# A change to a kernel

A Trainium2 kernel in raw Bass. Each change is traced through the code before it is run; then its result is given, and at the end why.

## The inputs

From the reference program:

~~~python
kernel_name = 'mk_vit_tower_cls_d1_tok_img1024_r4_28602a'
~~~

The reference program's inputs, by name, type and shape:

~~~text
x: float32 [8, 512, 256, 4]
cls_tok: float32 [1, 1, 256]
L0_tok_weight: float32 [256, 4]
L0_tok_weighted_sum: float32 [256, 256]
L0_attn_WQ: float32 [256, 256]
L0_attn_WK: float32 [256, 256]
L0_attn_WV: float32 [256, 256]
L0_attn_WO: float32 [256, 256]
L0_ffn_router_w: float32 [256, 8]
L0_ffn_router_b: float32 [8]
L0_ffn_w1: float32 [8, 256, 64]
L0_ffn_w2: float32 [8, 64, 1024]
L0_ffn_lin2_w: float32 [1024, 256]
L0_ffn_lin2_b: float32 [256]
~~~

## The kernel

This version passes the check below. Parts that the changes do not touch are left out, as marked.

~~~python
from contextlib import ExitStack
import concourse.bass as bass
from concourse import mybir
ALU = mybir.AluOpType
ACT = mybir.ActivationFunctionType
AX_X = mybir.AxisListType.X
F32 = mybir.dt.float32
BF16 = mybir.dt.bfloat16
P = 128
B, S, IN, DD = 8, 512, 256, 4
D, NH, DK = 256, 16, 16
NE, RK, F = 8, 64, 1024
NT = S // P
KX = IN * DD // P
HT = D // P
NC = NE * RK // P
NF = F // P
CHUNKS = 4 * NT
EPS = 1e-5
MASKED = -1e30
Q_PART = (0, 0, 1, 1, 0, 2)
K_PART = (0, 1, 0, 1, 2, 0)
STACK = DK * len(Q_PART)
MAX_UNITS = [(qt, h, n) for qt, n in ((0, 4), (1, 2), (2, 1), (3, 1)) for h in range(0, NH, n)]
EXP_UNITS = [[(j, 1) for j in range(4)], [(j, 1) for j in range(4)], [(0, 2), (2, 2)], [(0, 4)]]
# ... lines 26 to 56 stand in the diff
    [("ws", 0), ("ws", 1), ("wt",), ("wrep",)] + [("wtok", k) for k in range(KX)]
    + [("czt", 0), ("czt", 1), ("ck",), ("cv",)]
# ... lines 59 to 68 left out
def wait(eng, sem, value):
    if isinstance(value, int) and value <= 0:
        return
    eng.wait_ge(sem, value)
def first(b):
    return isinstance(b, int) and b == 0
# ... lines 75 to 80 left out
def units_of(c):
    n = S_EXP + sum(len(EXP_UNITS[k % NT]) for k in range(c))
    return [(n + i, j, w) for i, (j, w) in enumerate(EXP_UNITS[c % NT])]
class Steps:
    def __init__(self, eng, sem):
        self.eng, self.sem, self.base, self.n = eng, sem, 0, 0
# ... lines 87 to 96 left out
def build(nc, x, cls_tok, weight, wsum, WQ, WK, WV, WO, rw, rb, w1, w2, lw, lb, out):
    ctx = ExitStack()
    with ctx:
        def sb(name, shape, dt=F32):
            return ctx.enter_context(nc.sbuf_tensor(name, shape, dt))
        def sem(name):
            return ctx.enter_context(nc.semaphore(name))
        bank = [ctx.enter_context(nc.psum_tensor(f"bank{i}", [P, 512], F32)) for i in range(8)]
        scratch = nc.dram_tensor("qk_parts", (3, 4 * P, S), BF16, kind="Internal").ap()
        ident = sb("ident", [P, P])
        identb = sb("identb", [P, P], BF16)
        maskq = sb("maskq", [P, P], BF16)
        maskk = sb("maskk", [P, P], BF16)
# ... lines 110 to 116 stand in the diff
        wT = sb("wT", [DD, D])
        wtok = sb("wtok", [P, KX, D])
        wq = sb("wq", [P, HT, 2 * D])
# ... lines 120 to 126 stand in the diff
        bias = sb("bias", [P, D])
        vcls = sb("vcls", [P, NH, DK + 1])
        kc = sb("kc", [P, HT])
        kblk = sb("kblk", [P, HT, NH])
        xin = sb("xin", [P, 2, IN * DD])
        xT = sb("xT", [P, 4, 4 * P])
        hn = sb("hn", [P, NT, D])
        hc = sb("hc", [P, NT, D])
        x1 = sb("x1", [P, NT, D])
        x1b = sb("x1b", [P, NT, D])
        z = sb("z", [P, NT, D])
        zT = sb("zT", [P, HT, S])
        aT = sb("aT", [P, HT, S])
        stats = sb("stats", [P, NT, 6])
# ... lines 141 to 147 stand in the diff
        va = sb("va", [P, NT, NH, 2 * DK])
        cs = sb("cs", [P, NT, NH])
# ... lines 150 to 152 left out
        mT = sb("mT", [P, S], BF16)
# ... lines 154 to 156 left out
        ot = sb("ot", [P, 2, S])
# ... lines 158 to 161 left out
        lmax = sb("lmax", [P, NT])
# ... lines 163 to 167 left out
        tm = sb("tm", [P, 2, NE * RK])
        tT = sb("tT", [P, NC, S])
# ... lines 170 to 174 left out
        rest = tm
# ... lines 176 to 179 left out
        tok_w, attn_w, cls_in, ffn_in, ffn_w, last_bias = (
            sem(n) for n in ("tok_w", "attn_w", "cls_in", "ffn_in", "ffn_w", "last_bias"))
        x_full = [sem(f"x_full{i}") for i in range(2)]
        consts = sem("consts")
        dve_step = sem("dve_step")
        identb_ready, stack_set, va_set = sem("identb_ready"), sem("stack_set"), sem("va_set")
        kblk_ready, vcls_ready = sem("kblk_ready"), sem("vcls_ready")
# ... lines 187 to 193 stand in the diff
        qs_max = sem("qs_max")
        pv_used = sem("pv_used")
        pv_full, ot_ready = sem("pv_full"), sem("ot_ready")
        num_ready, at_ready = sem("num_ready"), sem("at_ready")
        x1b_ready = sem("x1b_ready")
# ... lines 199 to 201 left out
        def d_at(part, name, b):
            n = OFFSET[part][name]
            i, k = n % SLOTS, n // SLOTS
            return bank[5 + i], d_full[i], d_free[i], k if part == "pro" else b * (BODY_USES // SLOTS) + k
# ... lines 206 to 208 left out
        def written(eng, part, name, b):
            ps, full, free, k = d_at(part, name, b)
            eng.wait_ge(full, k + 1)
            return ps, free
        def taken(eng, part, name, b):
            ps, full, free, k = d_at(part, name, b)
            eng.wait_ge(free, k + 1)
        def scored(eng, n, b):
            ps, full, free, k = s_at(n, b)
            eng.wait_ge(full, k + 1)
            return ps, free
        def score_taken(eng, n, b):
            ps, full, free, k = s_at(n, b)
# ... lines 222 to 224 left out
        def _(sp):
            def load_x(b, t):
                if t >= 2:
                    written(sp, brought_up(b)[0], ("xt", t - 2, 1), brought_up(b)[1])
                elif not first(b):
                    written(sp, brought_up(b - 1)[0], ("xt", t + 2, 1), brought_up(b - 1)[1])
# ... lines 231 to 238 stand in the diff
                sp.wait_ge(scr_w, 3 * 16 * b + 48)
                for j in range(len(Q_PART)):
# ... lines 241 to 250 left out
            sp.dma_start(hc[:, 0, :], cls_tok[0].broadcast_to([P, D])).then_inc(cls_in, 16)
            load_x(0, 0)
            load_x(0, 1)
            sp.dma_start(wq[:, :, 0:D], WQ.rearrange("(k p) n -> p k n", p=P)).then_inc(attn_w, 16)
            sp.dma_start(wq[:, :, D:2 * D], WK.rearrange("(k p) n -> p k n", p=P)).then_inc(attn_w, 16)
# ... lines 256 to 262 stand in the diff
            sp.dma_start(bias[:, :], lb.rearrange("(a n) -> a n", a=1).broadcast_to([P, D])).then_inc(last_bias, 16)
            load_x(0, 2)
            load_x(0, 3)
            sp.dma_start(w2_sb[:, :, :], w2.rearrange("e r f -> (e r) f").rearrange("(c p) f -> p c f", p=P)).then_inc(ffn_w, 16)
            sp.dma_start(lw_sb[:, :, :], lw.rearrange("(c p) n -> p c n", p=P)).then_inc(ffn_w, 16)
# ... lines 268 to 288 left out
        def _(pool):
            G = nc.gpsimd
            step = Steps(pool, consts)
            step(G.memset(ident[:, :], 0.0))
# ... lines 293 to 299 stand in the diff
                                 pattern=[[P, 4], [1, P]], channel_multiplier=-4))
            step(G.affine_select(out=spread[:, :, :], in_=spread[:, :, :], compare_op=ALU.is_ge, fill=0.0, base=3,
# ... lines 302 to 323 left out
            step(G.affine_select(out=sel, in_=sel, compare_op=ALU.not_equal, fill=-1.0, base=-NH,
                            pattern=[[-1, NH]], channel_multiplier=1))
            assert step.n == CONSTS
# ... lines 327 to 335 stand in the diff
            def cls_values(b):
                pool.wait_ge(pcls_ready, b + 1)
                if first(b):
                    pool.wait_ge(vcls_ready, 2)
                wait(pool, num_ready, 4 * b)
# ... lines 341 to 344 left out
            def add_bias(part, b, j, tiles):
                taken(pool, part, ("wo", tiles - 1), b)
                wait(pool, out_stored, 16 * j)
                if first(j):
                    pool.wait_ge(last_bias, 16)
                G.tensor_tensor(x1b[:, 0:tiles, :], x1[:, 0:tiles, :],
                                bias[:, :].rearrange("p (a d) -> p a d", a=1).broadcast_to([P, tiles, D]),
# ... lines 352 to 367 stand in the diff
                turn("body", b)
            turn("last", B - 1, False)
        @block.scalar
        def _(act):
            A = nc.scalar
# ... lines 373 to 400 stand in the diff
                        wait(act, lin_full, b)
                    else:
                        act.wait_ge(g_used, (NF - 1) * b + f - 2)
                    ps, free = written(act, part, ("w2", f), b)
                    A.activation(g[:, f % 3, 0:n], ps[:, 0:n], ACT.Gelu).then_inc(free, 1)
            def exps(b, c):
                q, kt = (c - 2) // NT, (c - 2) % NT
                if kt == NT - 1:
                    wait(act, pv_full, 4 * b + q + 1)
                else:
                    wait(act, pv_used, (CHUNKS - 4) * b + (NT - 1) * q + kt + 1)
                n = S - P * (c % NT)
                for u, j, w in units_of(c):
# ... lines 414 to 423 stand in the diff
                A.activation(hc[:, :, :], hn[:, :, :], ACT.Copy).then_inc(hc_ready, 1)
            def turn(part, b, n, new=True):
                copy_h(b)
                gelus(part, b, n)
                act.wait_ge(cs_ready, b + 1)
                wait(act, ocls_ready, b)
# ... lines 430 to 450 stand in the diff
                turn("body", b, S)
            turn("last", B - 1, S, False)
            gelus("end", B, S)
        @block.vector
# ... lines 455 to 466 stand in the diff
                V.tensor_tensor(dif, even[:, :, 1], odd[:, :, 1], ALU.subtract)
                step(V.tensor_tensor(var, even[:, :, 2], odd[:, :, 2], ALU.add))
                V.tensor_scalar(mean, mean, 0.5, None, ALU.mult)
# ... lines 470 to 491 stand in the diff
                ps, free = written(dve, part, ("bt", q), b)
                group = ps[:, :].rearrange("p (t h d) -> p t h d", t=NT, h=4)
                wait(dve, at_ready, 4 * b + q)
                V.tensor_tensor(num[:, :, :, :], group[:, :, :, 0:DK + 1], ocls[:, :, 4 * q:4 * q + 4, :], ALU.add).then_inc(free, 1)
                taken(dve, part, ("bt", q), b)
                V.reciprocal(rden[:, :, :], num[:, :, :, DK]).then_inc(num_ready, 1)
                dve.wait_ge(num_ready, 4 * b + q + 1)
                o = at[:, :, 4 * DK * q:4 * DK * (q + 1)].rearrange("p t (h d) -> p t h d", h=4)
                r = rden[:, :, :].rearrange("p t (h a) -> p t h a", a=1).broadcast_to([P, NT, 4, DK])
                V.tensor_tensor(o, num[:, :, :, 0:DK], r, ALU.mult).then_inc(at_ready, 1)
            def router(part, b, j, tiles):
                ps, free = written(dve, part, ("rt",), b)
                logits = ps[:, 0:tiles * NE].rearrange("p (t e) -> p t e", e=NE)
# ... lines 505 to 512 stand in the diff
                step(V.tensor_tensor(own_lg, own_lg, over_experts(lsum), ALU.mult))
                shape = [P, tiles, NE, NE]
# ... lines 515 to 522 left out
                step(V.tensor_reduce(rank[:, 0:tiles, :], gt, AX_X, ALU.add))
# ... lines 524 to 550 stand in the diff
            def finish(b, tiles):
                dve.wait_ge(lin_full, b + 1)
                dve.wait_ge(x1b_ready, b + 1)
                for t in range(tiles):
                    V.tensor_tensor(x1b[:, t, :], bank[3 + t // 2][:, D * (t % 2):D * (t % 2 + 1)], x1b[:, t, :], ALU.add).then_inc(out_ready, 1)
            def maxima(b):
                ps, free = scored(dve, S_CLS, b)
                wait(dve, pcls_ready, b)
                V.tensor_copy(cs[:, :, :], ps[:, 0:NT * NH].rearrange("p (t h) -> p t h", h=NH)).then_inc(free, 1)
                for i, (qt, h, w) in enumerate(MAX_UNITS):
                    n = P * (qt + 1)
                    ps, free = scored(dve, S_MAX + i, b)
# ... lines 563 to 568 left out
                V.tensor_tensor(lo, top[:, :, :], hi, ALU.subtract).then_inc(mhl_ready, 1)
                dve.wait_ge(mhl_ready, b + 1)
                step(V.tensor_tensor(msum[:, :, :], hi, lo, ALU.add))
                V.tensor_tensor(cs[:, :, :], cs[:, :, :], msum[:, :, :], ALU.subtract).then_inc(cs_ready, 1)
            def max_rows(b):
# ... lines 574 to 595 stand in the diff
            V.memset(vcls[:, :, DK:DK + 1], 1.0).then_inc(vcls_ready, 1)
            V.tensor_copy(ks[STACK:P, :, :], select[STACK:P, :].rearrange("p (h a) -> p h a", a=1).broadcast_to([P - STACK, NH, S])).then_inc(stack_set, 1)
            taken(dve, "pro", ("wrep",), 0)
            for k in range(KX):
                ps, free = written(dve, "pro", ("wtok", k), 0)
# ... lines 601 to 604 left out
            ins.then_inc(kblk_ready, 1)
# ... lines 606 to 613 stand in the diff
            per = step.n - before
# ... lines 615 to 621 left out
        def _(pe):
            T = nc.tensor
            def d_bank(part, name, b):
                ps, full, free, k = d_at(part, name, b)
                wait(pe, free, k)
                return ps, full
            def s_bank(n, b):
                ps, full, free, k = s_at(n, b)
                wait(pe, free, k)
                return ps, full
            def transpose_tiles(part, name, b, src, tiles):
                for ht in range(HT):
                    ps, full = d_bank(part, (name, ht), b)
# ... lines 635 to 656 stand in the diff
                    ins = T.matmul(ps[:, 0:width], lhs(k), rhs(k), start=(k == 0), stop=(k == HT - 1))
                ins.then_inc(full, 1)
            def qk_tile(part, b, j):
                project(part, ("qk", j), b, lambda k: wq[:, k, j * P:(j + 1) * P], lambda k: zT[:, k, :], S)
            def back(part, b, q):
                pe.wait_ge(ot_ready, 4 * b + q + 1)
                ps, full = d_bank(part, ("bt", q), b)
                for t in range(NT):
                    ins = T.transpose(ps[:, t * P:(t + 1) * P], ot[:, q % 2, t * P:(t + 1) * P], ident[:, :])
                ins.then_inc(full, 1)
# ... lines 667 to 696 stand in the diff
                ps, full = d_bank(part, ("rt",), b)
# ... lines 698 to 717 stand in the diff
                    if first(b):
# ... lines 719 to 734 stand in the diff
                taken(pe, part, ("qk", 1), turn_)
                if first(b):
# ... lines 737 to 743 stand in the diff
                qt, h0, w = MAX_UNITS[i]
                n = P * (qt + 1)
                ps, full = s_bank(S_MAX + i, b)
                if i == 0:
                    pe.wait_ge(scr_r, 2 * len(Q_PART) * 16 * (b + 1))
                for j in range(w):
                    T.matmul(ps[:, j * n:(j + 1) * n], qs[0:STACK, h0 + j, qt * P:(qt + 1) * P], ks[0:STACK, h0 + j, 0:n],
                             start=True, stop=False, skip_group_check=True)
                    ins = T.matmul(ps[:, (j + 1) * n - P:(j + 1) * n], identb[:, :], maskq[:, :],
                                   start=False, stop=True, skip_group_check=True)
                ins.then_inc(full, 1)
            def turn_maxima(b):
                pe.wait_ge(mhl_ready, b + 1)
                ps, full = s_bank(S_MT, b)
                for t in range(NT):
                    ins = T.matmul(ps[STACK:P, t * P:(t + 1) * P], mhl[:, t, :], identb[:, :], start=True, stop=True)
                ins.then_inc(full, 1)
            def exp_unit(b, c, u, j, w):
                kt, n = c % NT, S - P * (c % NT)
                ps, full = s_bank(u, b)
                for i in range(w):
                    h = 4 * (c // NT) + j + i
                    T.matmul(ps[:, i * n:(i + 1) * n], ks[:, h, kt * P:(kt + 1) * P], qs[:, h, kt * P:S],
                             start=True, stop=False, skip_group_check=True)
                    ins = T.matmul(ps[:, i * n:i * n + P], identb[:, :], maskk[:, :], start=False, stop=True, skip_group_check=True)
                ins.then_inc(full, 1)
            def values(b, c):
                q, kt = c // NT, c % NT
                n = S - P * kt
                for u, _, _ in units_of(c):
                    score_taken(pe, u, b)
                if kt == 0:
                    if q < 2:
                        pe.wait_ge(out_ready, 4 * b + 1)
                    else:
                        pe.wait_ge(ot_ready, 4 * b + q - 1)
                for j in range(4):
# ... lines 781 to 815 stand in the diff
            pe.wait_ge(tok_w, 32)
# ... lines 817 to 833 left out
            transpose_tiles("pro", "czt", 0, z, 1)
# ... lines 835 to 842 left out
            project("pro", ("cv",), 0, lambda k: zT[:, k, 0:P], lambda k: wv[:, k, :], D)
# ... lines 844 to 851 stand in the diff
            with pe.Fori(1, B - 1) as b:
# ... lines 853 to 861 left out
def kernel(**inputs):
# ... lines 863 to 867 left out
    for name in INPUTS:
# ... lines 869 to 872 left out
        args.append(nc.dram_tensor("in_" + name, a.shape, mybir.dt.from_np(a.dtype), kind="ExternalInput").ap())
    args.append(nc.dram_tensor("out_h", (B, S + 1, D), F32, kind="ExternalOutput").ap())
# ... lines 875 to 877 left out
~~~

## The check

Each version is built for the chip and then run in the instruction-level simulator with its race detector on. The run must end, and the outputs must be finite and agree with the reference within bounds. A version can fail by a data race, a semaphore race, a deadlock, NaN or inf, wrong values, a read of memory that it has not written, or a refusal by the build. The simulator fills memory that was never written with NaN and refuses most reads of bytes that still belong to an earlier tile.

## Change 1, to the kernel above

~~~diff
--- before.py
+++ after.py
@@ -26,31 +26,31 @@
 N_EXP = 4 * sum(len(u) for u in EXP_UNITS)
 S_CLS, S_MAX, S_MT, S_EXP = 0, 1, 1 + len(MAX_UNITS), 2 + len(MAX_UNITS)
 S_USES = S_EXP + N_EXP
-MAX_FROM, MAX_PER_F = 2, 8
+MAX_FROM = 1
 SLOTS = 3
-CONSTS = 21
+CONSTS = 20
 def tok_uses(t):
     return [("xt", t, 0), ("xt", t, 1), ("tok", t)]
-def ffn_in_uses(tiles):
-    out = [("w1", 0)]
-    for t in range(tiles):
-        out += ([("w1", t + 1)] if t + 1 < tiles else []) + [("tt", t)]
-    return out
 def tail_uses(new, tiles):
-    out = [("zt1", 0), ("zt1", 1)] if new else []
+    def filler(*uses):
+        return list(uses) if new else []
+    out = filler(("zt1", 0), ("zt1", 1), ("qk", 0))
     out += [("bt", 3)] if tiles == NT else []
-    out += [("att", 0), ("att", 1)]
-    out += [("qk", 0), ("qk", 1)] if new else []
+    out += filler(("qk", 1)) + [("att", 0), ("att", 1)] + filler(("qk", 2))
     out += [("wo", t) for t in range(tiles)]
-    out += [("qk", 2), ("qk", 3)] + [("v", t) for t in range(NT)] if new else []
-    return out + [("zt2", 0), ("zt2", 1), ("rt",)] + ffn_in_uses(tiles)
+    out += filler(("qk", 3), ("v", 0), ("v", 1)) + [("zt2", 0), ("zt2", 1)] + filler(("v", 2)) + [("rt",)]
+    if tiles < NT:
+        return out + [("w1", 0), ("tt", 0)] + filler(("v", 3))
+    return out + [("w1", 0), ("w1", 1), ("w1", 2), ("tt", 0), ("w1", 3), ("tt", 1), ("tt", 2)] + filler(("v", 3)) + [("tt", 3)]
 def attention_uses(new):
-    out = []
-    for c in range(CHUNKS):
-        if new and c % 4 == 1:
-            out += tok_uses(c // 4)
-        if c % 4 == 2 and c > 4:
-            out.append(("bt", c // 4 - 1))
+    out = [("xt", 0, 0), ("xt", 0, 1)] if new else []
+    for q in range(4):
+        if new:
+            out.append(("tok", q))
+        if q:
+            out.append(("bt", q - 1))
+        if new and q + 1 < NT:
+            out += [("xt", q + 1, 0), ("xt", q + 1, 1)]
     return out
 W2_USES = [("w2", f) for f in range(NF)]
 PRO_ORDER = (
@@ -110,7 +110,6 @@
         spread4 = sb("spread4", [DD, P])
         headmask = sb("headmask", [P, HT, NH])
         lower = sb("lower", [P, NE, NE])
-        onerow = sb("onerow", [1, P])
         minus_half = sb("minus_half", [P, NT])
         select = sb("select", [P, NH], BF16)
         w_sb = sb("w_sb", [P, HT, DD])
@@ -120,7 +119,7 @@
         wv = sb("wv", [P, HT, D])
         wo = sb("wo", [P, HT, D])
         rw_sb = sb("rw_sb", [P, HT, NE])
-        rb_sb = sb("rb_sb", [1, NE])
+        rb_sb = sb("rb_sb", [P, NE])
         w1_sb = sb("w1_sb", [P, HT, NE * RK])
         w2_sb = sb("w2_sb", [P, NC, F])
         lw_sb = sb("lw_sb", [P, NF, D])
@@ -141,7 +140,7 @@
         mv = sb("mv", [P, 3, NT])
         veps = sb("veps", [P, NT])
         rstd = sb("rstd", [P, NT])
-        qk = sb("qk", [P, 4, S])
+        qT = sb("qT", [P, HT, S])
         parts = sb("parts", [P, 3, 4, S], BF16)
         qs = sb("qs", [P, NH, S], BF16)
         ks = sb("ks", [P, NH, S], BF16)
@@ -187,7 +186,7 @@
         hc_ready = sem("hc_ready")
         var_ready, rstd_ready = sem("var_ready"), sem("rstd_ready")
         z_ready = sem("z_ready")
-        part_ready, third_ready = sem("part_ready"), sem("third_ready")
+        first_ready, second_ready, third_ready = sem("first_ready"), sem("second_ready"), sem("third_ready")
         scr_w, scr_r = sem("scr_w"), sem("scr_r")
         mhl_ready, cs_ready, pcls_ready, ocls_ready = (
             sem(n) for n in ("mhl_ready", "cs_ready", "pcls_ready", "ocls_ready"))
@@ -231,8 +230,8 @@
                 sp.dma_start(xin[:, t % 2, :], x[b, t * P:(t + 1) * P, :]).then_inc(x_full[t % 2], 16)
             def stack(b):
                 wait(sp, scr_r, 2 * len(Q_PART) * 16 * b)
-                for p, (ready, count) in enumerate(((part_ready, 8 * b + 7), (part_ready, 8 * b + 8), (third_ready, 4 * b + 4))):
-                    sp.wait_ge(ready, count)
+                for p, ready in enumerate((first_ready, second_ready, third_ready)):
+                    sp.wait_ge(ready, 4 * b + 4)
                     sp.dma_start(scratch[p].rearrange("(a r) t -> r a t", r=P), parts[:, p, :, :]).then_inc(scr_w, 16)
                 if not first(b):
                     scored(sp, S_USES - 1, b - 1)
@@ -256,7 +255,7 @@
             sp.dma_start(wv[:, :, :], WV.rearrange("(k p) n -> p k n", p=P)).then_inc(attn_w, 16)
             sp.dma_start(wo[:, :, :], WO.rearrange("(k p) n -> p k n", p=P)).then_inc(attn_w, 16)
             sp.dma_start(rw_sb[:, :, :], rw.rearrange("(k p) n -> p k n", p=P)).then_inc(ffn_in, 16)
-            sp.dma_start(rb_sb[:, :], rb.rearrange("(a n) -> a n", a=1)).then_inc(ffn_in, 16)
+            sp.dma_start(rb_sb[:, :], rb.rearrange("(a n) -> a n", a=1).broadcast_to([P, NE])).then_inc(ffn_in, 16)
             for k in range(HT):
                 sp.dma_start(w1_sb[:, k, :].rearrange("p (e r) -> p e r", r=RK),
                              w1[:, k * P:(k + 1) * P, :].rearrange("e p r -> p e r")).then_inc(ffn_in, 16)
@@ -293,7 +292,6 @@
             step(G.affine_select(out=ident[:, :], in_=ident[:, :], compare_op=ALU.not_equal, fill=1.0, base=0,
                             pattern=[[-1, P]], channel_multiplier=1))
             step(G.memset(minus_half[:, :], -0.5))
-            step(G.memset(onerow[:, :], 1.0))
             step(G.memset(spread[:, :, :], 1.0))
             step(G.memset(spread4[:, :], 0.0))
             step(G.affine_select(out=spread[:, :, :], in_=spread[:, :, :], compare_op=ALU.is_ge, fill=0.0, base=0,
@@ -327,9 +325,9 @@
             def rsqrt(n, tiles):
                 pool.wait_ge(var_ready, n + 1)
                 G.tensor_tensor(rstd[:, 0:tiles], veps[:, 0:tiles], minus_half[:, 0:tiles], ALU.pow).then_inc(rstd_ready, 1)
-            def third_parts(b):
-                for j in range(4):
-                    pool.wait_ge(part_ready, 8 * b + 2 * j + 2)
+            def third_parts(b, tiles):
+                for j in tiles:
+                    pool.wait_ge(second_ready, 4 * b + j + 1)
                     if j == 0:
                         wait(pool, scr_w, 48 * b)
                     G.tensor_tensor(parts[:, 2, j, :], rest[:, j % 2, :], parts[:, 1, j, :], ALU.subtract).then_inc(third_ready, 1)
@@ -352,16 +350,18 @@
                                 ALU.add).then_inc(x1b_ready, 1)
             rsqrt(0, 1)
             rsqrt(1, NT)
+            third_parts(0, (0, 1))
             rsqrt(2, 1)
-            third_parts(0)
+            third_parts(0, (2, 3))
             add_bias("pro", 0, 0, 1)
             def turn(part, b, new=True):
                 cls_values(b)
                 if new:
                     rsqrt(2 * b + 3, NT)
+                    third_parts(b + 1, (0, 1))
                 rsqrt(2 * b + 4 if new else 2 * b + 3, NT)
                 if new:
-                    third_parts(b + 1)
+                    third_parts(b + 1, (2, 3))
                 add_bias(part, b, b + 1, NT)
             turn("body", 0)
             with pool.Fori(1, B - 1) as b:
@@ -373,28 +373,41 @@
             def copy(part, name, b, dst, src):
                 ps, free = written(act, part, name, b)
                 A.activation(dst, src(ps), ACT.Copy).then_inc(free, 1)
-            def tok(part, b, t):
-                copy(part, ("xt", t, 0), b, xT[:, 2 * (t % 2), :], lambda ps: ps[:, :])
-                copy(part, ("tok", t), b, hn[:, t, :], lambda ps: ps[:, 0:D])
-            def transposed(part, name, b, dst, tiles):
-                for ht in range(HT):
-                    copy(part, (name, ht), b, dst[:, ht, 0:tiles * P], lambda ps: ps[:, 0:tiles * P])
-            def tail(part, b, j, new, tiles):
-                if new:
-                    transposed(part, "zt1", b, zT, NT)
-                transposed(part, "att", b, aT, tiles)
-                if new:
-                    for i in range(4):
-                        copy(part, ("qk", i), b, qk[:, i, :], lambda ps: ps[:, :])
+            def first_part(part, b, nb, i):
+                if i == 0:
+                    wait(act, scr_w, 48 * nb)
+                ps, free = written(act, part, ("qk", i), b)
+                if i < HT:
+                    A.activation(qT[:, i, :], ps[:, :], ACT.Copy)
+                A.activation(parts[:, 0, i, :], ps[:, :], ACT.Copy).then_inc(first_ready, 1)
+            def v_tile(part, b, t):
+                copy(part, ("v", t), b, va[:, t, :, 0:DK], lambda ps: ps[:, 0:D].rearrange("p (h d) -> p h d", d=DK))
+            def tT_tile(part, b, t):
+                copy(part, ("tt", t), b, tT[:, :, t * P:(t + 1) * P], lambda ps: ps[:, :].rearrange("p (c n) -> p c n", c=NC))
+            def tail(part, b, nb, new, tiles):
+                if new:
+                    copy(part, ("zt1", 0), b, zT[:, 0, :], lambda ps: ps[:, :])
+                    first_part(part, b, nb, 0)
+                    first_part(part, b, nb, 1)
+                copy(part, ("att", 0), b, aT[:, 0, 0:tiles * P], lambda ps: ps[:, 0:tiles * P])
+                if new:
+                    first_part(part, b, nb, 2)
+                    first_part(part, b, nb, 3)
                     if part == "pro":
                         act.wait_ge(va_set, 1)
-                    for t in range(NT):
-                        copy(part, ("v", t), b, va[:, t, :, 0:DK], lambda ps: ps[:, 0:D].rearrange("p (h d) -> p h d", d=DK))
-                transposed(part, "zt2", b, zT, tiles)
+                    v_tile(part, b, 0)
+                    v_tile(part, b, 1)
+                copy(part, ("zt2", 0), b, aT[:, 0, 0:tiles * P], lambda ps: ps[:, 0:tiles * P])
+                if new:
+                    v_tile(part, b, 2)
                 taken(act, part, ("rt",), b)
                 A.activation(lg[:, 0:tiles, :], lg[:, 0:tiles, :], ACT.Exp).then_inc(lexp, 1)
-                for t in range(tiles):
-                    copy(part, ("tt", t), b, tT[:, :, t * P:(t + 1) * P], lambda ps: ps[:, :].rearrange("p (c n) -> p c n", c=NC))
+                for t in range(min(tiles, NT - 1)):
+                    tT_tile(part, b, t)
+                if new:
+                    v_tile(part, b, 3)
+                if tiles == NT:
+                    tT_tile(part, b, NT - 1)
             def gelus(part, b, n):
                 for f in range(NF):
                     if f < 3:
@@ -414,10 +427,6 @@
                     ps, free = scored(act, u, b)
                     A.activation(pt[:, c % 2, j:j + w, 0:n], ps[:, 0:w * n].rearrange("p (h n) -> p h n", h=w),
                                  ACT.Exp, scale=DK ** -0.5).then_inc(free, 1)
-            def take_group(b, q):
-                act.wait_ge(pv_full, 4 * b + q + 1)
-                wait(act, num_ready, 4 * b + q - 1)
-                A.activation(ot[:, q % 2, :], bank[3 + q % 2][:, :], ACT.Copy).then_inc(ot_ready, 1)
             def copy_h(b):
                 part, turn_ = tail_of(b)
                 taken(act, part, ("wo", 0 if first(b) else NT - 1), turn_)
@@ -430,21 +439,15 @@
                 A.activation(pcls[:, :, :], cs[:, :, :], ACT.Exp, scale=DK ** -0.5).then_inc(pcls_ready, 1)
                 for c in range(CHUNKS):
                     exps(b, c)
-                    if new and c % 4 == 1:
-                        tok(part, b, c // 4)
-                    if c % 4 == 0 and c:
-                        take_group(b, c // 4 - 1)
-                take_group(b, 3)
                 tail(part, b, b + 1, new, NT)
             for i in range(HT):
                 copy("pro", ("ws", i), 0, wsT[:, i, :], lambda ps: ps[:, 0:D])
             copy("pro", ("wt",), 0, wT[:, :], lambda ps: ps[0:DD, 0:D])
             copy("pro", ("wrep",), 0, wrep, lambda ps: ps[:, 0:D])
-            transposed("pro", "czt", 0, zT, 1)
+            for ht in range(HT):
+                copy("pro", ("czt", ht), 0, zT[:, ht, 0:P], lambda ps: ps[:, 0:P])
             copy("pro", ("ck",), 0, kc[:, :], lambda ps: ps[:, 0:HT * P].rearrange("p (a n) -> p a n", n=P)[:, :, 0])
             copy("pro", ("cv",), 0, vcls[:, :, 0:DK], lambda ps: ps[:, 0:D].rearrange("p (h d) -> p h d", d=DK))
-            for t in range(NT):
-                tok("pro", 0, t)
             tail("pro", 0, 0, True, 1)
             turn("body", 0, P)
             with act.Fori(1, B - 1) as b:
@@ -455,12 +458,7 @@
         def _(dve):
             V = nc.vector
             step = Steps(dve, dve_step)
-            def layer_norm(n, src, tiles, arrived=None):
-                for t in range(tiles):
-                    if arrived:
-                        arrived(t)
-                    ins = V.bn_stats(stats[:, t, :], src[:, t, :])
-                step(ins)
+            def layer_norm(n, src, tiles, meanwhile=None):
                 even, odd = stats[:, 0:tiles, 0:3], stats[:, 0:tiles, 3:6]
                 mean, dif, var = mv[:, 0, 0:tiles], mv[:, 1, 0:tiles], mv[:, 2, 0:tiles]
                 V.tensor_tensor(mean, even[:, :, 1], odd[:, :, 1], ALU.add)
@@ -470,22 +468,33 @@
                 V.tensor_scalar(var, var, 1.0 / D, EPS, ALU.mult, ALU.add)
                 step(V.scalar_tensor_tensor(out=dif, in0=dif, scalar=0.25, in1=dif, op0=ALU.mult, op1=ALU.mult))
                 V.tensor_tensor(veps[:, 0:tiles], var, dif, ALU.add).then_inc(var_ready, 1)
+                if meanwhile:
+                    meanwhile()
                 dve.wait_ge(rstd_ready, n + 1)
                 for t in range(tiles):
                     ins = V.tensor_scalar(z[:, t, :], src[:, t, :], mv[:, 0, t:t + 1], rstd[:, t:t + 1], ALU.subtract, ALU.mult)
                 ins.then_inc(z_ready, 1)
-            def tok(part, b, t):
-                ps, free = written(dve, part, ("xt", t, 1), b)
-                V.tensor_copy(xT[:, 2 * (t % 2) + 1, :], ps[:, :]).then_inc(free, 1)
+            def copy(part, name, b, dst, src):
+                ps, free = written(dve, part, name, b)
+                V.tensor_copy(dst, src(ps)).then_inc(free, 1)
+            def take_x(part, b, t, half):
+                copy(part, ("xt", t, half), b, xT[:, 2 * (t % 2) + half, :], lambda ps: ps[:, :])
+            def take_h(part, b, t):
+                if part != "pro" and t == 0:
+                    dve.wait_ge(hc_ready, b + 1)
+                copy(part, ("tok", t), b, hn[:, t, :], lambda ps: ps[:, 0:D])
+                taken(dve, part, ("tok", t), b)
+                step(V.bn_stats(stats[:, t, :], hn[:, t, :]))
             def split(part, b, nb, j):
+                dve.wait_ge(first_ready, 4 * nb + j + 1)
+                wait(dve, third_ready, 4 * nb + j - 1)
+                ps, free = written(dve, part, ("qk", j), b)
+                V.tensor_tensor(rest[:, j % 2, :], ps[:, :], parts[:, 0, j, :], ALU.subtract).then_inc(free, 1)
                 taken(dve, part, ("qk", j), b)
-                if j == 0:
-                    wait(dve, scr_w, 48 * nb)
-                V.tensor_copy(parts[:, 0, j, :], qk[:, j, :]).then_inc(part_ready, 1)
-                dve.wait_ge(part_ready, 8 * nb + 2 * j + 1)
-                wait(dve, third_ready, 4 * nb + j - 1)
-                step(V.tensor_tensor(rest[:, j % 2, :], qk[:, j, :], parts[:, 0, j, :], ALU.subtract))
-                V.tensor_copy(parts[:, 1, j, :], rest[:, j % 2, :]).then_inc(part_ready, 1)
+                V.tensor_copy(parts[:, 1, j, :], rest[:, j % 2, :]).then_inc(second_ready, 1)
+            def take_group(b, q):
+                dve.wait_ge(pv_full, 4 * b + q + 1)
+                V.tensor_copy(ot[:, q % 2, :], bank[3 + q % 2][:, :]).then_inc(ot_ready, 1)
             def normalise(part, b, q):
                 if q == 0:
                     dve.wait_ge(ocls_ready, b + 1)
@@ -505,8 +514,12 @@
                 own_lg = lg[:, 0:tiles, :]
                 def over_experts(a):
                     return a[:, 0:tiles].rearrange("p (t a) -> p t a", a=1).broadcast_to([P, tiles, NE])
-                step(V.tensor_reduce(lmax[:, 0:tiles], logits, AX_X, ALU.max))
-                V.tensor_tensor(own_lg, logits, over_experts(lmax), ALU.subtract).then_inc(free, 1)
+                bias_lg = rb_sb[:, :].rearrange("p (a e) -> p a e", a=1).broadcast_to([P, tiles, NE])
+                if first(j):
+                    dve.wait_ge(ffn_in, 64)
+                step(V.tensor_tensor(own_lg, logits, bias_lg, ALU.add))
+                step(V.tensor_reduce(lmax[:, 0:tiles], own_lg, AX_X, ALU.max))
+                V.tensor_tensor(own_lg, own_lg, over_experts(lmax), ALU.subtract).then_inc(free, 1)
                 dve.wait_ge(lexp, j + 1)
                 step(V.tensor_reduce(lsum[:, 0:tiles], own_lg, AX_X, ALU.add))
                 step(V.reciprocal(lsum[:, 0:tiles], lsum[:, 0:tiles]))
@@ -524,27 +537,36 @@
                 step(V.scalar_tensor_tensor(out=mw[:, 0:tiles, :], in0=rank[:, 0:tiles, :], scalar=2.0,
                                             in1=own_lg, op0=ALU.is_lt, op1=ALU.mult))
             def tail(part, b, j, new, tiles):
+                if new:
+                    copy(part, ("zt1", 1), b, zT[:, 1, :], lambda ps: ps[:, :])
+                if tiles == NT:
+                    take_group(b, 3)
+                if new:
+                    split(part, b, j, 0)
                 if tiles == NT:
                     normalise(part, b, 3)
                 if new:
-                    split(part, b, j, 0)
                     split(part, b, j, 1)
+                copy(part, ("att", 1), b, aT[:, 1, 0:tiles * P], lambda ps: ps[:, 0:tiles * P])
+                if new:
+                    split(part, b, j, 2)
                 for t in range(tiles):
                     if part != "pro" and t == 0:
                         dve.wait_ge(hc_ready, b + 1)
                         dve.wait_ge(x1b_ready, b + 1)
                     ps, free = written(dve, part, ("wo", t), b)
                     V.tensor_tensor(x1[:, t, :], ps[:, 0:D], hc[:, t, :], ALU.add).then_inc(free, 1)
-                if new:
-                    written(dve, part, ("zt1", 1), b)
+                    taken(dve, part, ("wo", t), b)
+                    step(V.bn_stats(stats[:, t, :], x1[:, t, :]))
                 n = {"pro": 2, "last": 2 * B + 1}[part] if part != "body" else 2 * b + 4
-                layer_norm(n, x1, tiles, lambda t: taken(dve, part, ("wo", t), b))
-                if new:
-                    split(part, b, j, 2)
-                    split(part, b, j, 3)
+                layer_norm(n, x1, tiles, (lambda: split(part, b, j, 3)) if new else None)
+                copy(part, ("zt2", 1), b, aT[:, 1, 0:tiles * P], lambda ps: ps[:, 0:tiles * P])
+                if new:
                     dve.wait_ge(third_ready, 4 * j + 4)
                 router(part, b, j, tiles)
                 for t in range(tiles):
+                    if t >= 2:
+                        written(dve, part, ("tt", t - 2), b)
                     ps, free = written(dve, part, ("w1", t), b)
                     V.tensor_tensor(tm[:, t % 2, :].rearrange("p (e r) -> p e r", r=RK), ps[:, :].rearrange("p (e r) -> p e r", r=RK),
                                     mw[:, t, :].rearrange("p (e a) -> p e a", a=1).broadcast_to([P, NE, RK]), ALU.mult).then_inc(free, 1)
@@ -574,22 +596,33 @@
                 ps, free = scored(dve, S_MT, b)
                 V.tensor_copy(mT[STACK:P, :], ps[STACK:P, :]).then_inc(free, 1)
                 score_taken(dve, S_MT, b)
-                V.tensor_copy(qs[STACK:P, :, :], mT[STACK:P, :].rearrange("p (a t) -> p a t", a=1).broadcast_to([P - STACK, NH, S])).then_inc(qs_max, 1)
+                for q in range(4):
+                    V.tensor_copy(qs[STACK:P, 4 * q:4 * q + 4, :],
+                                  mT[STACK:P, :].rearrange("p (a t) -> p a t", a=1).broadcast_to([P - STACK, 4, S])).then_inc(qs_max, 1)
             def turn(part, b, tiles, new=True):
                 maxima(b)
                 max_rows(b)
+                if new:
+                    take_x(part, b, 0, 0)
+                    take_x(part, b, 0, 1)
                 finish(b, tiles)
-                for c in range(CHUNKS):
-                    if new and c % 4 == 1:
-                        tok(part, b, c // 4)
-                    if c % 4 == 2 and c > 4:
-                        normalise(part, b, c // 4 - 1)
-                if new:
-                    layer_norm(2 * b + 3, hn, NT, lambda t: taken(dve, part, ("tok", t), b))
+                for q in range(4):
+                    if q:
+                        take_group(b, q - 1)
+                    if new:
+                        take_h(part, b, q)
+                    if q:
+                        normalise(part, b, q - 1)
+                    if new and q + 1 < NT:
+                        take_x(part, b, q + 1, 0)
+                        take_x(part, b, q + 1, 1)
+                if new:
+                    layer_norm(2 * b + 3, hn, NT)
                 tail(part, b, b + 1, new, NT)
             dve.wait_ge(consts, CONSTS)
             V.tensor_copy(identb[:, :], ident[:, :]).then_inc(identb_ready, 1)
             dve.wait_ge(cls_in, 16)
+            step(V.bn_stats(stats[:, 0, :], hc[:, 0, :]))
             layer_norm(0, hc, 1)
             V.memset(va[:, :, :, DK:DK + 1], 1.0)
             V.memset(va[:, :, :, DK + 1:2 * DK], 0.0).then_inc(va_set, 1)
@@ -606,8 +639,10 @@
             taken(dve, "pro", ("cv",), 0)
             V.tensor_copy(at[:, 0, :].rearrange("p (h d) -> p h d", d=DK), vcls[:, :, 0:DK]).then_inc(vcls_ready, 1)
             for t in range(NT):
-                tok("pro", 0, t)
-            layer_norm(1, hn, NT, lambda t: taken(dve, "pro", ("tok", t), 0))
+                take_x("pro", 0, t, 0)
+                take_x("pro", 0, t, 1)
+                take_h("pro", 0, t)
+            layer_norm(1, hn, NT)
             tail("pro", 0, 0, True, 1)
             before = step.n
             turn("body", 0, 1)
@@ -635,22 +670,25 @@
                     for t in range(tiles):
                         ins = T.transpose(ps[:, t * P:(t + 1) * P], src[:, t, ht * P:(ht + 1) * P], ident[:, :])
                     ins.then_inc(full, 1)
-            def xt(part, b, t):
+            def xt(part, b, t, half):
                 nb = 0 if part == "pro" else b + 1
-                pe.wait_ge(x_full[t % 2], 32 * nb + 16 * (t // 2) + 16)
-                for half in range(2):
-                    ps, full = d_bank(part, ("xt", t, half), b)
-                    for k in range(4):
-                        ins = T.transpose(ps[:, k * P:(k + 1) * P], xin[:, t % 2, (4 * half + k) * P:(4 * half + k + 1) * P], ident[:, :])
+                if half == 0:
+                    pe.wait_ge(x_full[t % 2], 32 * nb + 16 * (t // 2) + 16)
+                ps, full = d_bank(part, ("xt", t, half), b)
+                for k in range(4):
+                    ins = T.transpose(ps[:, k * P:(k + 1) * P], xin[:, t % 2, (4 * half + k) * P:(4 * half + k + 1) * P], ident[:, :])
+                ins.then_inc(full, 1)
+            def tok(part, b, t, half):
+                taken(pe, part, ("xt", t, half), b)
+                if half == 0:
+                    ps, full = d_bank(part, ("tok", t), b)
+                else:
+                    ps, full, _, _ = d_at(part, ("tok", t), b)
+                for k in range(4):
+                    ins = T.matmul(ps[:, 0:D], xT[:, 2 * (t % 2) + half, k * P:(k + 1) * P], wtok[:, 4 * half + k, :],
+                                   start=(half == 0 and k == 0), stop=(half == 1 and k == 3), skip_group_check=True)
+                if half == 1:
                     ins.then_inc(full, 1)
-            def tok(part, b, t):
-                taken(pe, part, ("xt", t, 0), b)
-                taken(pe, part, ("xt", t, 1), b)
-                ps, full = d_bank(part, ("tok", t), b)
-                for k in range(KX):
-                    ins = T.matmul(ps[:, 0:D], xT[:, 2 * (t % 2) + k // 4, (k % 4) * P:(k % 4 + 1) * P], wtok[:, k, :],
-                                   start=(k == 0), stop=(k == KX - 1))
-                ins.then_inc(full, 1)
             def project(part, name, b, lhs, rhs, width):
                 ps, full = d_bank(part, name, b)
                 for k in range(HT):
@@ -667,30 +705,45 @@
             def both(part, name, b):
                 taken(pe, part, (name, 0), b)
                 taken(pe, part, (name, 1), b)
+            def v_tile(part, b, t):
+                project(part, ("v", t), b, lambda k: zT[:, k, t * P:(t + 1) * P], lambda k: wv[:, k, :], D)
+            def weighted(part, b, t):
+                taken(pe, part, ("w1", t), b)
+                ps, full = d_bank(part, ("tt", t), b)
+                for c in range(NC):
+                    ins = T.transpose(ps[:, c * P:(c + 1) * P], tm[:, t % 2, c * P:(c + 1) * P], ident[:, :])
+                ins.then_inc(full, 1)
             def tail(part, b, new, tiles):
                 if new:
                     pe.wait_ge(z_ready, 2 if part == "pro" else 2 * b + 4)
                     transpose_tiles(part, "zt1", b, z, NT)
                 if tiles == NT:
+                    values(b, CHUNKS - 1)
+                if new:
+                    both(part, "zt1", b)
+                    qk_tile(part, b, 0)
+                if tiles == NT:
                     back(part, b, 3)
+                if new:
+                    qk_tile(part, b, 1)
+                if tiles == NT:
                     pe.wait_ge(at_ready, 4 * b + 4)
                 else:
                     pe.wait_ge(vcls_ready, 2)
                 transpose_tiles(part, "att", b, at, tiles)
                 if new:
-                    both(part, "zt1", b)
-                    qk_tile(part, b, 0)
-                    qk_tile(part, b, 1)
+                    qk_tile(part, b, 2)
                 both(part, "att", b)
                 for t in range(tiles):
                     project(part, ("wo", t), b, lambda k: aT[:, k, t * P:(t + 1) * P], lambda k: wo[:, k, :], D)
                 if new:
-                    qk_tile(part, b, 2)
                     qk_tile(part, b, 3)
-                    for t in range(NT):
-                        project(part, ("v", t), b, lambda k: zT[:, k, t * P:(t + 1) * P], lambda k: wv[:, k, :], D)
+                    v_tile(part, b, 0)
+                    v_tile(part, b, 1)
                 pe.wait_ge(z_ready, 2 * b + 5 if part == "body" else {"pro": 3, "last": 2 * B + 2}[part])
                 transpose_tiles(part, "zt2", b, z, tiles)
+                if new:
+                    v_tile(part, b, 2)
                 both(part, "zt2", b)
                 if part == "pro":
                     pe.wait_ge(ffn_in, 64)
@@ -698,20 +751,21 @@
                 for t in range(tiles):
                     o = ps[:, t * NE:(t + 1) * NE]
                     for k in range(HT):
-                        T.matmul(o, zT[:, k, t * P:(t + 1) * P], rw_sb[:, k, :], start=(k == 0), stop=False)
-                    ins = T.matmul(o, onerow[:, :], rb_sb[:, :], start=False, stop=True)
-                ins.then_inc(full, 1)
-                for use in ffn_in_uses(tiles):
-                    t = use[1]
-                    if use[0] == "w1":
-                        project(part, use, b, lambda k: zT[:, k, t * P:(t + 1) * P], lambda k: w1_sb[:, k, :], NE * RK)
-                    else:
-                        taken(pe, part, ("w1", t), b)
-                        ps, full = d_bank(part, use, b)
-                        for c in range(NC):
-                            ins = T.transpose(ps[:, c * P:(c + 1) * P], tm[:, t % 2, c * P:(c + 1) * P], ident[:, :])
-                        ins.then_inc(full, 1)
-            def ffn_mid(part, b, f, n):
+                        ins = T.matmul(o, aT[:, k, t * P:(t + 1) * P], rw_sb[:, k, :], start=(k == 0), stop=(k == HT - 1))
+                ins.then_inc(full, 1)
+                for t in range(min(tiles, NT - 1)):
+                    project(part, ("w1", t), b, lambda k: aT[:, k, t * P:(t + 1) * P], lambda k: w1_sb[:, k, :], NE * RK)
+                weighted(part, b, 0)
+                if tiles == NT:
+                    t = NT - 1
+                    project(part, ("w1", t), b, lambda k: aT[:, k, t * P:(t + 1) * P], lambda k: w1_sb[:, k, :], NE * RK)
+                    weighted(part, b, 1)
+                    weighted(part, b, 2)
+                if new:
+                    v_tile(part, b, 3)
+                if tiles == NT:
+                    weighted(part, b, 3)
+            def ffn_mid(part, b, f, n, between=lambda: None):
                 if f == 0:
                     for t in range(n // P):
                         taken(pe, tail_of(b)[0], ("tt", t), tail_of(b)[1])
@@ -719,16 +773,23 @@
                         pe.wait_ge(ffn_w, 32)
                 ps, full = d_bank(part, ("w2", f), b)
                 for c in range(NC):
-                    ins = T.matmul(ps[:, 0:n], w2_sb[:, c, f * P:(f + 1) * P], tT[:, c, 0:n], start=(c == 0), stop=(c == NC - 1))
-                ins.then_inc(full, 1)
-            def ffn_out(part, b, f, n):
+                    ins = T.matmul(ps[:, 0:n], w2_sb[:, c, f * P:(f + 1) * P], tT[:, c, 0:n], start=(c == 0), stop=(c == NC - 1),
+                                   skip_group_check=True)
+                    if c < NC - 1:
+                        between()
+                ins.then_inc(full, 1)
+                between()
+            def ffn_out(part, b, f, n, between=lambda: None):
                 taken(pe, part, ("w2", f), b)
                 if f == 0:
                     wait(pe, ot_ready, 4 * b)
                 for t in range(n // P):
                     ins = T.matmul(bank[3 + t // 2][:, D * (t % 2):D * (t % 2 + 1)], g[:, f % 3, t * P:(t + 1) * P], lw_sb[:, f, :],
                                    start=(f == 0 and t % 2 == 0), stop=(f == NF - 1), skip_group_check=True)
+                    if t < n // P - 1:
+                        between()
                 ins.then_inc(g_used if f < NF - 1 else lin_full, 1)
+                between()
             def cls_scores(b):
                 ps, full = s_bank(S_CLS, b)
                 part, turn_ = brought_up(b)
@@ -737,7 +798,7 @@
                     pe.wait_ge(kblk_ready, 1)
                 for qt in range(NT):
                     for ht in range(HT):
-                        ins = T.matmul(ps[:, qt * NH:(qt + 1) * NH], qk[:, ht, qt * P:(qt + 1) * P], kblk[:, ht, :],
+                        ins = T.matmul(ps[:, qt * NH:(qt + 1) * NH], qT[:, ht, qt * P:(qt + 1) * P], kblk[:, ht, :],
                                        start=(ht == 0), stop=(ht == HT - 1))
                 ins.then_inc(full, 1)
             def max_unit(b, i):
@@ -781,35 +842,60 @@
                     ins = T.matmul(bank[3 + q % 2][32 * j:32 * j + 32, P * kt:S], va[:, kt, 4 * q + j, :], pt[:, c % 2, j, 0:n],
                                    start=(kt == 0), stop=(kt == NT - 1), skip_group_check=True)
                 ins.then_inc(pv_full if kt == NT - 1 else pv_used, 1)
+            def attend_group(part, b, q, new):
+                c = NT * q
+                pe.wait_ge(qs_max, 4 * b + q + 1)
+                units = [[lambda c=c, u=u: exp_unit(b, c, *u) for u in units_of(c)] for c in range(c, c + NT)]
+                units[0][0]()
+                units[0][1]()
+                if q:
+                    values(b, c - 1)
+                if new:
+                    tok(part, b, q, 0)
+                units[0][2]()
+                if new:
+                    tok(part, b, q, 1)
+                units[0][3]()
+                units[1][0]()
+                values(b, c)
+                units[1][1]()
+                if q:
+                    back(part, b, q - 1)
+                units[1][2]()
+                if new and q + 1 < NT:
+                    xt(part, b, q + 1, 0)
+                units[1][3]()
+                units[2][0]()
+                values(b, c + 1)
+                if new and q + 1 < NT:
+                    xt(part, b, q + 1, 1)
+                units[2][1]()
+                units[3][0]()
+                values(b, c + 2)
             def turn(part, b, n, new=True):
-                done = 0
-                for f in range(NF):
-                    ffn_mid(part, b, f, n)
-                    if f:
-                        ffn_out(part, b, f - 1, n)
+                units = iter(range(len(MAX_UNITS)))
+                def one_unit():
+                    for i in units:
+                        max_unit(b, i)
+                        break
+                for f in range(NF - 1):
+                    between = one_unit if f >= MAX_FROM else lambda: None
                     if f == MAX_FROM:
                         cls_scores(b)
-                    if f >= MAX_FROM:
-                        for i in range(done, min(done + MAX_PER_F, len(MAX_UNITS))):
-                            max_unit(b, i)
-                        done += MAX_PER_F
+                    ffn_mid(part, b, f, n, between)
+                    if f:
+                        ffn_out(part, b, f - 1, n, between)
+                for i in units:
+                    max_unit(b, i)
+                ffn_mid(part, b, NF - 1, n)
+                ffn_out(part, b, NF - 2, n)
+                turn_maxima(b)
+                if new:
+                    xt(part, b, 0, 0)
+                    xt(part, b, 0, 1)
                 ffn_out(part, b, NF - 1, n)
-                turn_maxima(b)
-                if new:
-                    xt(part, b, 0)
-                pe.wait_ge(qs_max, b + 1)
-                for c in range(CHUNKS):
-                    for u, j, w in units_of(c):
-                        exp_unit(b, c, u, j, w)
-                    if c:
-                        values(b, c - 1)
-                    if new and c % 4 == 1:
-                        if c > 1:
-                            xt(part, b, c // 4)
-                        tok(part, b, c // 4)
-                    if c % 4 == 2 and c > 4:
-                        back(part, b, c // 4 - 1)
-                values(b, CHUNKS - 1)
+                for q in range(4):
+                    attend_group(part, b, q, new)
                 tail(part, b, new, NT)
             pe.wait_ge(consts, CONSTS)
             pe.wait_ge(identb_ready, 1)
@@ -844,8 +930,10 @@
             for i in range(KX):
                 taken(pe, "pro", ("wtok", i), 0)
             for t in range(NT):
-                xt("pro", 0, t)
-                tok("pro", 0, t)
+                for half in range(2):
+                    xt("pro", 0, t, half)
+                for half in range(2):
+                    tok("pro", 0, t, half)
             tail("pro", 0, True, 1)
             pe.wait_ge(stack_set, 1)
             turn("body", 0, P)
~~~

### Trace

1. Hunks in order.
- Constants and use lists: MAX_FROM 1, CONSTS 20, new D-bank order in `tail_uses` and `attention_uses`.
- Tiles: `onerow` gone, `rb_sb` [P, NE], `qk` [P,4,S] replaced by `qT` [P,HT,S].
- Semaphores: `part_ready` becomes `first_ready` and `second_ready`.
- SP: `stack` waits; the `rb` broadcast DMA.
- Pool: one memset fewer; `third_parts` in two halves.
- ACT: `first_part`, `v_tile`, `tT_tile`; loses `tok`, `take_group`, half the copies; zt2 goes to `aT`.
- DVE: `take_x`, `take_h`, `take_group`; `split` from PSUM; bias in the router; `qs_max` counts 4 per turn.
- PE: split `xt`/`tok`, new tail order, max units between FFN matmuls, `attend_group`.

2. Ring counts. Body: 8 w2, then 8 xt + 4 tok + 3 bt = 15, then tail 2+4+1+2+4+4+2+1+4+4 = 28; total 51 = 17·3, as before, so `BODY_USES // SLOTS` stays exact. The prologue tail is 18 uses in both versions. CONSTS drops by one with one removed `step`.

3. Does PE issue match the lists? Turn: w2 0..7, then `xt(part, b, 0, 0)`, `xt(part, b, 0, 1)`; per group tok q, bt q-1, xt q+1 halves. The second half of `tok` uses `d_at` and claims no new slot. Tail: zt1, qk0, bt3, qk1, att, qk2, wo, qk3, v0, v1, zt2, v2, rt, w1 0-2, tt0, w1 3, tt1, tt2, v3, tt3. All match. With tiles=1: w1 0, tt0, v3 matches. With new=False fillers vanish on both sides.

4. D-ring deadlock in the tail. Each use needs the third one back freed: qk1 needs zt1_1; att0 needs qk0; att1 needs bt3; qk2 needs qk1; wo2 needs qk2. DVE runs zt1_1, group 3, split 0, normalise 3, split 1, att1, split 2, wo, so every release precedes the need. zt2_0 needs qk3, released by split 3 in `meanwhile`; PE has waited z_ready for zt2 anyway. w1 2 needs rt, released by the router subtract. w1 3 needs w1 1. tt1 needs w1 2, whose DVE consumer waits `written(dve, part, ("tt", t - 2), b)`, tt0, already issued. v3 needs w1 3, whose consumer waits tt1, already issued. ACT order tt0, tt1, tt2, v3, tt3 equals PE order. Prologue: v0 needs qk2, v1 needs wo0, zt2_0 needs qk3; same consumers. No cycle.

5. Pool against DVE. Split 2 needs third_ready ≥ 4nb+1, split 3 ≥ 4nb+2; Pool issues thirds 0 and 1 after rsqrt(2b+3), needing second_ready 4nb+1 and 4nb+2. Split 3 comes after `.then_inc(var_ready, 1)`, so rsqrt(2b+4) can run, and thirds 2 and 3 follow. `rest` is `tm`: split 2 overwrites slot 0 after third 0, split 3 slot 1 after third 1. tm's FFN use waits `third_ready, 4 * j + 4`. Closed.

6. Is a qk bank read by ACT and DVE at once? The Trainium skill's PSUM page says two engines on one bank × quadrant collide, reads included. DVE waits `first_ready, 4 * nb + j + 1`, raised by ACT's second read; ACT is strict FIFO. The only free increment is DVE's subtract, so one release per use. qT, written by the earlier ACT instruction, is read by PE after taken qk 1, hence after split 1, hence after first_ready. Its next overwrite follows a qk written after `cls_scores` on PE.

7. `parts`: ACT waits `scr_w, 48 * nb` at i=0; DVE's part 1 is gated through first_ready, Pool has its own wait. SP waits all three at 4b+4: four increments per turn each.

8. S ring. Order CLS, 44 max units, MT, exps. Max units for n=512: from f=1 to 6, 24 calls in mid and 24 in out, 44 used, iterator empty. For n=128: 24+6=30, the other 14 in `for i in units`. Interleaved matmuls go to other banks, so an open w2 or tok group keeps its bits. Exps: chunk 4 needs values(2), at the end of group 0; chunk 5 needs pv_full from values(3), issued after two units of chunk 4. Chunk 15 needs values(13), before `units[2][1]`. ACT no longer waits on D work inside the exps. Closed.

9. Attention group on DVE: take_group(q-1), take_h(q), normalise(q-1), take_x(q+1). PE: values(c-1), tok q, back(q-1), xt q+1. Same order. `ot[q%2]` is reused after normalise(q-2) waited for its bt transpose. Banks 3 and 4: values q≥2 wait ot_ready 4b+q-1, the copy two groups back; q<2 waits out_ready 4b+1, all stores of `finish` (1+4b increments). ffn_out f=0 waits ot_ready 4b. Four increments per turn remain. xT[2·(t%2)+half] is rewritten for t+2 after PE's tok t, since xt t+2 follows it on PE.

10. hn, stats, hc. `copy_h` now reads DVE's hn; it waits taken wo, later on DVE than hn. take_h(0) waits hc_ready b+1 before overwriting. bn_stats waits its producer with `taken`; x1 statistics come after hn's were read. mean is settled before the later `step`, and split 3 does not touch mv.

11. Moved reads of zT and aT. zt2 no longer overwrites zT, so v2 and v3 read the zt1 data; the next zt1 comes later on PE. aT's rewrite follows wo matmuls. z is rewritten by LN 2b+4 after DVE waited zt1_1's full. va v0 is rewritten after values(15), which precedes qk0 on PE. PE's later readers of va wait for ACT's exps, after the v copies.

12. Router: `rb_sb` is filled by a broadcast DMA; DVE waits ffn_in 64 = four DMAs (rw, rb, two w1). One PSUM operand, one SBUF, output SBUF: legal. The in-place subtract follows a `step`; free releases ACT's Exp after it. `step.n` per turn is the same for tiles 1 and 4, as `finish` has no step.

13. Does the early xt stall the turn? xt(b,0) now precedes ffn_out(NF-1), and take_x precedes `finish(b)`. If SP loaded x[b+1] tile 0 only after storing turn b, it would be a cycle. SP's loop is left out; the printed prefetch `load_x` for t=0 waits only for the previous turn's xt(2,1), so it can run earlier. This stays the one open point.

14. qs_max: four increments per turn against 4b+q+1. Rows 96..127 are written after S_MT, after all older exps. SBUF shrinks by about 4 KiB.

15. Forecast: every traced order and count closes. The riskiest new access is the shared qk bank read, closed by `dve.wait_ge(first_ready, 4 * nb + j + 1)`. The residue is SP's unseen loop. A pass is expected.

Verdict before the run: it passes the check (chance of passing: 82 in 100).

### Result

The version passed the check.

## Why change 1 passed

A near version deadlocked:

~~~text
DeadlockException: Deadlock detected!
simulate(): machine quiescent with 56 timeline(s) still parked — deadlock:
  core 0 I-103: parked on SemWait { wait: SyncWait { sync_type: semaphore, id: 131, ant_name: Some("first_ready"), wait_mode: sem_ge_imm, wait_value: Some(8), wait_reg: None }, receive_overhead_ns: 0 }
  core 0 I-1435: parked on SemWait { wait: SyncWait { sync_type: semaphore, id: 107, ant_name: Some("d_full1"), wait_mode: sem_ge_imm, wait_value: Some(27), wait_reg: None }, receive_overhead_ns: 7 }
[cut]
~~~

From that version to this one:

~~~diff
--- before.py
+++ after.py
@@ -549,4 +549,6 @@
                     split(part, b, j, 1)
                 copy(part, ("att", 1), b, aT[:, 1, 0:tiles * P], lambda ps: ps[:, 0:tiles * P])
+                if new:
+                    split(part, b, j, 2)
                 for t in range(tiles):
                     if part != "pro" and t == 0:
@@ -558,7 +560,5 @@
                     step(V.bn_stats(stats[:, t, :], x1[:, t, :]))
                 n = {"pro": 2, "last": 2 * B + 1}[part] if part != "body" else 2 * b + 4
-                layer_norm(n, x1, tiles, (lambda: split(part, b, j, 2)) if new else None)
-                if new:
-                    split(part, b, j, 3)
+                layer_norm(n, x1, tiles, (lambda: split(part, b, j, 3)) if new else None)
                 copy(part, ("zt2", 1), b, aT[:, 1, 0:tiles * P], lambda ps: ps[:, 0:tiles * P])
                 if new:
~~~

The place most easily broken is the three-slot D ring in the body tail, and the rule comes from the code: `wait(pe, free, k)` lets PE reuse a slot only after the use three back is released. The tail order is zt1 0, zt1 1, qk 0, bt 3, qk 1, att 0, att 1, qk 2, wo 0, wo 1, wo 2, so wo 2 needs the slot of qk 2. Only the subtract in `split` releases a qk slot. `split(part, b, j, 2)` now stands before the `for t in range(tiles)` loop, so DVE frees qk 2 before it waits for any wo tile.

The near version ran split 2 as `meanwhile`, after all four wo tiles. PE then waited for DVE to free qk 2, and DVE waited for wo 2. The prologue escaped because its tail has one wo tile.

The message fits. If the body ring starts at use 46 (16 + 12 + 18 in the prologue; part of that list is left out), wo 2 is use 46 + 33 = 79, which is slot 1, value 27: the parked `d_full1` wait, likely DVE's. `first_ready` ≥ 8 is likely SP's `4 * b + 4` at b = 1: PE never reaches qk 3, so ACT's eighth increment never comes.

The trace in hindsight. Step 4 decided it: "wo2 needs qk2", with DVE running split 2 before wo. That is exactly the dependence the near version broke. Recounts agree: 8 + 15 + 28 = 51 uses, 44 max units against 24 + 24 calls, 24 + 6 with 14 left over, and ffn_in 64 from four DMAs. Step 13 rested on SP's left-out loop and left its timing open; the pass settles that the early `xt` does not stall the run in the simulator. The collision question of step 6 is closed by `dve.wait_ge(first_ready, 4 * nb + j + 1)`; a chip run is not run.

To carry over. When uses of a slot ring are reordered, list the use three back for each one and check that the releasing engine reaches that release before it waits for the later use, separately for the one-tile and the four-tile tail.
